# A change to a kernel

A Trainium2 kernel in raw Bass. Each change is traced through the code before it is run; then its result is given, and at the end why.

## The inputs

The reference program's inputs, by name, type and shape:

~~~text
r_dense: float32 [2048, 13]
r_sparse_idx: int32 [2048, 26]
L0_rec_emb_tables: float32 [26, 12500, 64]
L0_rec_dw1: float32 [13, 64]
L0_rec_db1: float32 [64]
L0_rec_dw2: float32 [64, 64]
L0_rec_db2: float32 [64]
L0_rec_ow1: float32 [2079, 512]
L0_rec_ob1: float32 [512]
L0_rec_ow2: float32 [512, 256]
L0_rec_ob2: float32 [256]
L0_rec_ow3: float32 [256, 128]
L0_rec_ob3: float32 [128]
L0_rec_ow4: float32 [128, 1]
L0_rec_ob4: float32 [1]
~~~

## The kernel

This version passes the check below.

~~~python
from contextlib import ExitStack
import numpy as np
import concourse.bass as bass
from concourse import mybir
F32 = mybir.dt.float32
I32 = mybir.dt.int32
U32 = mybir.dt.uint32
ALU = mybir.AluOpType
ACT = mybir.ActivationFunctionType
P = 128
GROUPS = [(0, 4), (4, 8), (8, 12), (12, 13)]
HALVES = [(0, 8), (8, 13)]
BATCH = 4
def kernel_body(
    nc: bass.Bass,
    dense_t: bass.AP,
    idx: bass.AP,
    first: bass.AP,
    table: bass.AP,
    dw1: bass.AP,
    dw2: bass.AP,
    ow1: bass.AP,
    ow1_pairs: bass.AP,
    ow2: bass.AP,
    ow3: bass.AP,
    ow4: bass.AP,
    biases: bass.AP,
    ident: bass.AP,
    out: bass.AP,
    V: int,
):
    ND, B = dense_t.shape
    D = dw1.shape[1]
    H1, H2, H3 = ow1.shape[1], ow2.shape[1], ow3.shape[1]
    TILES = B // P
    NF = idx.shape[2]
    NP = NF // 2
    SLOTS = NF + 1
    NDELTA = (SLOTS - 1) // 2
    NPAIR = SLOTS * NDELTA
    QUAD = 32
    PC = 3
    PR = ow1_pairs.shape[0] // PC
    M1, M2 = H1 // P, H2 // P
    CHUNK = 512
    RING = 4
    NG = len(GROUPS)
    N = BATCH * P
    BATCHES = TILES // BATCH
    SETS = P // QUAD
    HALF = QUAD // 2
    GCOLS = SETS * SLOTS
    assert PR * PC >= NPAIR + 1 and PR <= P and 2 * D == P and H3 == P and H1 == CHUNK and GROUPS[-1][1] == NP
    with ExitStack() as ctx:
        def sb(name, shape, dt=F32):
            return ctx.enter_context(nc.sbuf_tensor(name, shape, dt))
        def psum(name, shape):
            return ctx.enter_context(nc.psum_tensor(name, shape, F32))
        def sem(name):
            return ctx.enter_context(nc.semaphore(name))
        tr_ps = psum("tr_ps", [P, 2, CHUNK])
        gram_ps = psum("gram_ps", [P, SETS, CHUNK])
        l1_ps = psum("l1_ps", [P, CHUNK])
        top_ps = psum("top_ps", [P, CHUNK])
        first_sb = sb("first_sb", [P, 2, NF], I32)
        idx_raw = sb("idx_raw", [P, TILES, NF], I32)
        wrap = sb("wrap", [P, TILES, NF])
        idx_f = sb("idx_f", [P, TILES, NF])
        rows = sb("rows", [P, TILES, NF], U32)
        emb = sb("emb", [P, RING, NP, 2 * D])
        feat = [sb(f"feat{i}", [P, NP, P]) for i in range(3)]
        slots = [sb(f"slots{i}", [D, QUAD, SETS, QUAD]) for i in range(2)]
        gram_c = sb("gram_c", [P, QUAD, SLOTS])
        gram_b = sb("gram_b", [P, SLOTS + NDELTA, QUAD])
        pairs_b = sb("pairs_b", [P, PC * PR])
        pairs = sb("pairs", [PR, PC, P])
        dense_sb = sb("dense_sb", [ND, B])
        dense_h = sb("dense_h", [D, B])
        dense_e = sb("dense_e", [D, B])
        dw1_sb = sb("dw1_sb", [ND, D])
        dw2_sb = sb("dw2_sb", [D, D])
        w1_sb = sb("w1_sb", [P, NP, H1])
        w1d_sb = sb("w1d_sb", [D, H1])
        w1p_sb = sb("w1p_sb", [PR, PC, H1])
        w2_sb = sb("w2_sb", [P, M1, H2])
        w3_sb = sb("w3_sb", [P, M2, H3])
        w4_sb = sb("w4_sb", [P, 1])
        bias_sb = sb("bias_sb", [P, 6])
        ident_sb = sb("ident_sb", [P, P])
        h1 = sb("h1", [P, H1])
        h1t = [sb(f"h1t{i}", [P, M1, N]) for i in range(2)]
        h2 = sb("h2", [P, M2, N])
        h3 = sb("h3", [P, N])
        y = sb("y", [1, B])
        OB2, OB3, DB1, DB2, OB4 = 0, M2, M2 + 1, M2 + 2, M2 + 3
        first_in = sem("first_in")
        idx_in = sem("idx_in")
        dense_w_in = sem("dense_w_in")
        ident_in = sem("ident_in")
        w1_in = [sem(f"w1_in{n}") for n in range(NG)]
        w1x_in = sem("w1x_in")
        w234_in = sem("w234_in")
        gathered = [[sem(f"gathered{r}_{n}") for n in range(NG)] for r in range(RING)]
        out_stored = sem("out_stored")
        idx_step = sem("idx_step")
        rows_in = sem("rows_in")
        consts_in = sem("consts_in")
        dense1_done = sem("dense1_done")
        dense2_done = sem("dense2_done")
        dense_h_ready = sem("dense_h_ready")
        dense_e_ready = sem("dense_e_ready")
        transposed = sem("transposed")
        feat_act = sem("feat_act")
        feat_dve = sem("feat_dve")
        dense_slot = sem("dense_slot")
        slots_act = sem("slots_act")
        slots_dve = sem("slots_dve")
        gram_done = sem("gram_done")
        gram_act = sem("gram_act")
        gram_dve = sem("gram_dve")
        gram_turned = sem("gram_turned")
        gram_ext = sem("gram_ext")
        pairs_picked = sem("pairs_picked")
        pairs_turned = sem("pairs_turned")
        pairs_in = sem("pairs_in")
        l1_done = sem("l1_done")
        h1_ready = sem("h1_ready")
        h1_turned = sem("h1_turned")
        h1t_ready = sem("h1t_ready")
        l2_done = sem("l2_done")
        h2_act = sem("h2_act")
        h2_dve = sem("h2_dve")
        l3_done = sem("l3_done")
        h3_ready = sem("h3_ready")
        l4_done = sem("l4_done")
        y_ready = sem("y_ready")
        w1_dram = ow1[D:D + NP * P, :].rearrange("(k p) n -> p k n", p=P)
        block = ctx.enter_context(nc.Block())
        LAST = TILES + BATCH + 3
        def stage(t):
            b, s = divmod(t - BATCH - 2, BATCH)
            return (b, s) if 0 <= b < BATCHES else (None, None)
        @block.sync
        def _(sp):
            sp.dma_start(first_sb[:], first).then_inc(first_in, 16)
            sp.dma_start(ident_sb[:], ident).then_inc(ident_in, 16)
            for n, (a, b) in enumerate(GROUPS):
                sp.dma_start(w1_sb[:, a:b, :], w1_dram[:, a:b, :]).then_inc(w1_in[n], 16)
            sp.dma_start(w1d_sb[:], ow1[0:D, :]).then_inc(w1x_in, 16)
            sp.dma_start(w1p_sb[:], ow1_pairs.rearrange("(c r) n -> r c n", r=PR)).then_inc(w1x_in, 16)
            sp.dma_start(w2_sb[:], ow2.rearrange("(k p) n -> p k n", p=P)).then_inc(w234_in, 16)
            sp.dma_start(w3_sb[:], ow3.rearrange("(k p) n -> p k n", p=P)).then_inc(w234_in, 16)
            sp.dma_start(w4_sb[:], ow4).then_inc(w234_in, 16)
            sp.wait_ge(y_ready, BATCHES)
            sp.dma_start(out.rearrange("b o -> o b"), y[:]).then_inc(out_stored, 16)
            sp.wait_ge(out_stored, 16)
        @block.gpsimd
        def _(pool):
            for t in range(TILES):
                pool.wait_ge(rows_in, min(t, 1) + 1)
                if t >= 1:
                    pool.wait_ge(transposed, (t - 1) * NG + 2)
                for n, (a, b) in enumerate(GROUPS):
                    for c in range(2 * a, 2 * b):
                        pool.indirect_dma_start(
                            out=emb[:, t % RING, c // 2, c % 2 * D:(c % 2 + 1) * D], out_offset=None, in_=table,
                            in_offset=bass.IndirectOffsetOnAxis(ap=rows[:, t, c:c + 1], axis=0),
                        ).then_inc(gathered[t % RING][n], 16)
        @block.vector
        def _(dve):
            step = 0
            for a, b in ((0, 1), (1, TILES)):
                if a == 0:
                    dve.wait_ge(first_in, 16)
                    r = first_sb[:, 1:2, :]
                else:
                    dve.wait_ge(idx_in, 16)
                    r = idx_raw[:, a:b, :]
                w, f = wrap[:, a:b, :], idx_f[:, a:b, :]
                base = first_sb[:, 0:1, :].to_broadcast([P, b - a, NF])
                nc.vector.tensor_scalar(w, r, 0.0, float(V), ALU.is_lt, ALU.mult).then_inc(idx_step, 1)
                dve.wait_ge(idx_step, step + 1)
                nc.vector.scalar_tensor_tensor(out=f, in0=r, scalar=float(-V), in1=w,
                                               op0=ALU.max, op1=ALU.add).then_inc(idx_step, 1)
                dve.wait_ge(idx_step, step + 2)
                nc.vector.scalar_tensor_tensor(out=rows[:, a:b, :], in0=f, scalar=float(V - 1), in1=base,
                                               op0=ALU.min, op1=ALU.add).then_inc(rows_in, 1)
                step += 2
            for i in range(2):
                nc.vector.memset(slots[i][:, :, :, SLOTS:QUAD], 0.0).then_inc(consts_in, 1)
            nc.vector.memset(pairs_b[:, NPAIR:NPAIR + 1], 1.0).then_inc(consts_in, 1)
            nc.vector.memset(pairs_b[:, NPAIR + 1:PC * PR], 0.0).then_inc(consts_in, 1)
            dve.wait_ge(dense_w_in, 4 * 16)
            def evac_features(t, n):
                a, b = GROUPS[n]
                src = tr_ps[:, n % 2, 0:(b - a) * P].rearrange("p (k c) -> p k c", c=P)
                dve.wait_ge(transposed, t * NG + n + 1)
                nc.vector.tensor_copy(feat[t % 3][:, a:b, :], src).then_inc(feat_dve, 1)
            def odd_slots(t, h):
                a, b = HALVES[h]
                src = feat[t % 3][D:P, a:b, :].rearrange("p k (c i) -> p i c k", i=QUAD)
                dve.wait_ge(feat_act, 2 * t + h + 1)
                dve.wait_ge(feat_dve, 2 * t + h + 1)
                nc.vector.tensor_copy(slots[t % 2][:, :, :, NP + a:NP + b], src).then_inc(slots_dve, 1)
            def pairs_copy(t):
                dve.wait_ge(pairs_turned, t + 1)
                nc.vector.tensor_copy(pairs[:], tr_ps[0:PR, 0, 0:PC * P].rearrange(
                    "p (c b) -> p c b", b=P)).then_inc(pairs_in, 1)
            def hidden1_turn(t):
                dve.wait_ge(h1_turned, t + 1)
                c = t % BATCH * P
                nc.vector.tensor_copy(h1t[t // BATCH % 2][:, :, c:c + P],
                                      top_ps[:].rearrange("p (m b) -> p m b", b=P)).then_inc(h1t_ready, 1)
            def gram_copies(t, half):
                dve.wait_ge(gram_done, 2 * t + half + 1)
                for q in (2, 3):
                    src = gram_ps[q * QUAD:(q + 1) * QUAD, :, q * SLOTS:q * SLOTS + (SETS - 1) * GCOLS + SLOTS]
                    src = bass.AP(tensor=src.tensor, offset=src.offset,
                                  ap=[src.ap[0], [CHUNK, SETS], [GCOLS, SETS], [1, SLOTS]])
                    last = nc.vector.tensor_copy(
                        gram_c[q * QUAD:(q + 1) * QUAD, half * HALF:(half + 1) * HALF, :].rearrange(
                            "p (k r) g -> p k r g", r=SETS), src)
                last.then_inc(gram_dve, 1)
            def turn_gram(t):
                dve.wait_ge(gram_act, 2 * t + 2)
                dve.wait_ge(gram_dve, 2 * t + 2)
                nc.vector.transpose(gram_b[:, 0:SLOTS, :],
                                    gram_c[:].rearrange("p i g -> p g i")).then_inc(gram_turned, 1)
            def hidden2(b):
                dve.wait_ge(l2_done, b * M2 + 2)
                nc.vector.tensor_scalar(h2[:, 1, :], top_ps[:], bias_sb[:, OB2 + 1:OB2 + 2], 0.0,
                                        ALU.add, ALU.max).then_inc(h2_dve, 1)
            for t in range(LAST):
                if stage(t - 1)[1] == 1:
                    hidden2(stage(t - 1)[0])
                if 2 <= t < TILES + 2:
                    gram_copies(t - 2, 1)
                if t < TILES:
                    evac_features(t, 1)
                if 2 <= t < TILES + 2:
                    turn_gram(t - 2)
                if t < TILES:
                    evac_features(t, 3)
                if 3 <= t < TILES + 3:
                    hidden1_turn(t - 3)
                if 2 <= t < TILES + 2:
                    pairs_copy(t - 2)
                if 1 <= t < TILES + 1:
                    gram_copies(t - 1, 0)
                if t < TILES:
                    odd_slots(t, 0)
                    odd_slots(t, 1)
        @block.scalar
        def _(act):
            act.dma_start(idx_raw[:], idx).then_inc(idx_in, 16)
            act.dma_start(bias_sb[:], biases).then_inc(dense_w_in, 16)
            act.dma_start(dense_sb[:], dense_t).then_inc(dense_w_in, 16)
            act.dma_start(dw1_sb[:], dw1).then_inc(dense_w_in, 16)
            act.dma_start(dw2_sb[:], dw2).then_inc(dense_w_in, 16)
            act.wait_ge(dense_w_in, 4 * 16)
            for c in range(B // CHUNK):
                cols = slice(c * CHUNK, (c + 1) * CHUNK)
                act.wait_ge(dense1_done, c + 1)
                nc.scalar.activation(dense_h[:, cols], gram_ps[0:D, c, :], ACT.Relu,
                                     bias=bias_sb[0:D, DB1:DB1 + 1]).then_inc(dense_h_ready, 1)
            for c in range(B // CHUNK):
                cols = slice(c * CHUNK, (c + 1) * CHUNK)
                act.wait_ge(dense2_done, c + 1)
                nc.scalar.activation(dense_e[:, cols], gram_ps[0:D, c, :], ACT.Relu,
                                     bias=bias_sb[0:D, DB2:DB2 + 1]).then_inc(dense_e_ready, 1)
            act.wait_ge(dense_e_ready, B // CHUNK)
            def evac_features(t, n):
                a, b = GROUPS[n]
                src = tr_ps[:, n % 2, 0:(b - a) * P].rearrange("p (k c) -> p k c", c=P)
                act.wait_ge(transposed, t * NG + n + 1)
                nc.scalar.copy(feat[t % 3][:, a:b, :], src).then_inc(feat_act, 1)
            def even_slots(t, h):
                a, b = HALVES[h]
                src = feat[t % 3][0:D, a:b, :].rearrange("p k (c i) -> p i c k", i=QUAD)
                act.wait_ge(feat_act, 2 * t + h + 1)
                act.wait_ge(feat_dve, 2 * t + h + 1)
                nc.scalar.copy(slots[t % 2][:, :, :, a:b], src).then_inc(slots_act, 1)
            def gram_copies(t, half):
                act.wait_ge(gram_done, 2 * t + half + 1)
                for q in (0, 1):
                    src = gram_ps[q * QUAD:(q + 1) * QUAD, :, q * SLOTS:q * SLOTS + (SETS - 1) * GCOLS + SLOTS]
                    src = bass.AP(tensor=src.tensor, offset=src.offset,
                                  ap=[src.ap[0], [CHUNK, SETS], [GCOLS, SETS], [1, SLOTS]])
                    last = nc.scalar.copy(
                        gram_c[q * QUAD:(q + 1) * QUAD, half * HALF:(half + 1) * HALF, :].rearrange(
                            "p (k r) g -> p k r g", r=SETS), src)
                last.then_inc(gram_act, 1)
            def pick_pairs(t):
                act.wait_ge(gram_turned, t + 1)
                nc.scalar.copy(gram_b[:, SLOTS:SLOTS + NDELTA, SLOTS - NDELTA:SLOTS],
                               gram_b[:, 0:NDELTA, SLOTS - NDELTA:SLOTS]).then_inc(gram_ext, 1)
                act.wait_ge(gram_ext, t + 1)
                flat = gram_b[:].rearrange("p g f -> p (g f)")
                src = bass.AP(tensor=flat.tensor, offset=flat.offset + QUAD,
                              ap=[flat.ap[0], [QUAD + 1, SLOTS], [QUAD, NDELTA]])
                nc.scalar.copy(pairs_b[:, 0:NPAIR].rearrange("p (s d) -> p s d", d=NDELTA), src).then_inc(
                    pairs_picked, 1)
            def hidden1(t):
                act.wait_ge(l1_done, t + 1)
                nc.scalar.activation(h1[:], l1_ps[:], ACT.Relu).then_inc(h1_ready, 1)
            def hidden2(b):
                act.wait_ge(l2_done, b * M2 + 1)
                nc.scalar.activation(h2[:, 0, :], top_ps[:], ACT.Relu,
                                     bias=bias_sb[:, OB2:OB2 + 1]).then_inc(h2_act, 1)
            def hidden3(b):
                act.wait_ge(l3_done, b + 1)
                nc.scalar.activation(h3[:], top_ps[:], ACT.Relu,
                                     bias=bias_sb[:, OB3:OB3 + 1]).then_inc(h3_ready, 1)
            def result(b):
                act.wait_ge(l4_done, b + 1)
                nc.scalar.activation(y[0:1, b * N:(b + 1) * N], top_ps[0:1, :], ACT.Identity,
                                     bias=bias_sb[0:1, OB4:OB4 + 1]).then_inc(y_ready, 1)
            def dense_slots(t):
                nc.scalar.copy(slots[t % 2][:, :, :, NF], dense_e[:, t * P:(t + 1) * P].rearrange(
                    "p (c i) -> p i c", i=QUAD)).then_inc(dense_slot, 1)
            for t in range(LAST):
                if 3 <= t < TILES + 3:
                    hidden1(t - 3)
                b, s = stage(t - 1)
                if s == 0:
                    hidden2(b)
                elif s == 2:
                    hidden3(b)
                elif s == 3:
                    result(b)
                if 2 <= t < TILES + 2:
                    gram_copies(t - 2, 1)
                if t < TILES:
                    evac_features(t, 0)
                    evac_features(t, 2)
                if 2 <= t < TILES + 2:
                    pick_pairs(t - 2)
                if 1 <= t < TILES + 1:
                    gram_copies(t - 1, 0)
                if t < TILES:
                    dense_slots(t)
                    even_slots(t, 0)
                    even_slots(t, 1)
        @block.tensor
        def _(pe):
            pe.wait_ge(dense_w_in, 4 * 16)
            for c in range(B // CHUNK):
                nc.tensor.matmul(gram_ps[0:D, c, :], dw1_sb[:], dense_sb[:, c * CHUNK:(c + 1) * CHUNK],
                                 start=True, stop=True).then_inc(dense1_done, 1)
            for c in range(B // CHUNK):
                pe.wait_ge(dense_h_ready, c + 1)
                nc.tensor.matmul(gram_ps[0:D, c, :], dw2_sb[:], dense_h[:, c * CHUNK:(c + 1) * CHUNK],
                                 start=True, stop=True).then_inc(dense2_done, 1)
            pe.wait_ge(ident_in, 16)
            pe.wait_ge(consts_in, 4)
            pe.wait_ge(dense_e_ready, B // CHUNK)
            def transposes(t, n):
                a, b = GROUPS[n]
                if n == 0:
                    if t >= 3:
                        pe.wait_ge(pairs_in, t - 2)
                    elif t >= 1:
                        pe.wait_ge(feat_act, 2 * t)
                elif 2 * t + n // 2 > 0:
                    pe.wait_ge((feat_act, feat_dve)[n % 2], 2 * t + n // 2)
                pe.wait_ge(gathered[t % RING][n], (t // RING + 1) * 32 * (b - a))
                for k in range(a, b):
                    last = nc.tensor.transpose(tr_ps[:, n % 2, (k - a) * P:(k - a + 1) * P], emb[:, t % RING, k, :],
                                               ident_sb[:])
                last.then_inc(transposed, 1)
            def turn_pairs(t):
                pe.wait_ge(feat_act, 2 * min(t + 3, TILES))
                if t >= 1:
                    pe.wait_ge(pairs_in, t)
                pe.wait_ge(pairs_picked, t + 1)
                for c in range(PC):
                    mm = nc.tensor.transpose(tr_ps[0:PR, 0, c * P:(c + 1) * P],
                                             pairs_b[:, c * PR:(c + 1) * PR], ident_sb[:])
                mm.then_inc(pairs_turned, 1)
            def gram(t, half):
                if half == 0:
                    pe.wait_ge(dense_slot, t + 1)
                    pe.wait_ge(slots_act, 2 * t + 2)
                    pe.wait_ge(slots_dve, 2 * t + 2)
                if 2 * t + half > 0:
                    pe.wait_ge(gram_act, 2 * t + half)
                    pe.wait_ge(gram_dve, 2 * t + half)
                for i in range(half * HALF, (half + 1) * HALF):
                    k, r = i % HALF // SETS, i % SETS
                    mm = nc.tensor.matmul(gram_ps[:, k, r * GCOLS:(r + 1) * GCOLS], slots[t % 2][:, i].rearrange("p c f -> p (c f)"),
                                          slots[t % 2][:, i, :, 0:SLOTS],
                                          start=True, stop=True)
                mm.then_inc(gram_done, 1)
            def layer1_begins(t):
                if t >= 1:
                    pe.wait_ge(h1_ready, t)
                if t == 0:
                    pe.wait_ge(w1x_in, 32)
                    for s in w1_in:
                        pe.wait_ge(s, 16)
                pe.wait_ge(feat_act, 2 * t + 2)
                pe.wait_ge(feat_dve, 2 * t + 2)
                nc.tensor.matmul(l1_ps[:], dense_e[:, t * P:(t + 1) * P], w1d_sb[:], start=True, stop=False)
            def layer1(t, ks):
                for k in ks:
                    nc.tensor.matmul(l1_ps[:], feat[t % 3][:, k, :], w1_sb[:, k, :], start=False, stop=False)
            def layer1_pairs(t):
                pe.wait_ge(pairs_in, t + 1)
                for c in range(PC):
                    mm = nc.tensor.matmul(l1_ps[:], pairs[:, c, :], w1p_sb[:, c, :], start=False, stop=c == PC - 1)
                mm.then_inc(l1_done, 1)
            def turn_hidden1(t):
                pe.wait_ge(h1_ready, t + 1)
                if t >= 1:
                    pe.wait_ge(h1t_ready, t)
                b, s = stage(t + 2)
                if s is not None:
                    pe.wait_ge((h2_act, h2_dve, h3_ready, y_ready)[s], b + 1)
                for m in range(M1):
                    mm = nc.tensor.transpose(top_ps[:, m * P:(m + 1) * P], h1[:, m * P:(m + 1) * P], ident_sb[:])
                mm.then_inc(h1_turned, 1)
            def upper(t):
                b, s = stage(t)
                if t == BATCH + 2:
                    pe.wait_ge(w234_in, 48)
                pe.wait_ge(h1t_ready, min(t - 2, TILES))
                if s in (0, 1):
                    if s == 1:
                        pe.wait_ge(h2_act, b + 1)
                    for k in range(M1):
                        mm = nc.tensor.matmul(top_ps[:], w2_sb[:, k, s * P:(s + 1) * P], h1t[b % 2][:, k, :],
                                              start=(k == 0), stop=(k == M1 - 1))
                    mm.then_inc(l2_done, 1)
                elif s == 2:
                    pe.wait_ge(h2_act, b + 1)
                    pe.wait_ge(h2_dve, b + 1)
                    for k in range(M2):
                        mm = nc.tensor.matmul(top_ps[:], w3_sb[:, k, :], h2[:, k, :],
                                              start=(k == 0), stop=(k == M2 - 1))
                    mm.then_inc(l3_done, 1)
                else:
                    pe.wait_ge(h3_ready, b + 1)
                    nc.tensor.matmul(top_ps[0:1, :], w4_sb[:], h3[:], start=True, stop=True).then_inc(l4_done, 1)
            for t in range(LAST):
                if t < TILES:
                    transposes(t, 0)
                    transposes(t, 1)
                if 3 <= t < TILES + 3:
                    turn_hidden1(t - 3)
                if t < TILES:
                    transposes(t, 2)
                    transposes(t, 3)
                if 1 <= t < TILES + 1:
                    gram(t - 1, 0)
                if 2 <= t < TILES + 2:
                    turn_pairs(t - 2)
                    layer1_begins(t - 2)
                    layer1(t - 2, range(0, 4))
                if 1 <= t < TILES + 1:
                    gram(t - 1, 1)
                if 2 <= t < TILES + 2:
                    layer1(t - 2, range(4, NP))
                    layer1_pairs(t - 2)
                if stage(t)[0] is not None:
                    upper(t)
def pair_rows(slots, deltas, emb_of_slot):
    n = len(emb_of_slot)
    number = {}
    for f in range(n):
        for g in range(f + 1, n):
            number[f, g] = len(number)
    order = []
    for s in range(slots):
        for d in range(1, deltas + 1):
            f, g = emb_of_slot[s], emb_of_slot[(s + d) % slots]
            order.append(number[min(f, g), max(f, g)])
    return order
def kernel(**inputs):
    import numpy as _np
    import concourse.bacc as _bacc
    from concourse import mybir as _mybir
    from concourse.bass_utils import run_bass_kernel_spmd as _run
    x = {k.removeprefix("L0_rec_"): _np.asarray(v) for k, v in inputs.items()}
    NF, V, D = x["emb_tables"].shape
    B = x["r_dense"].shape[0]
    NP, SLOTS = NF // 2, NF + 1
    tiles = B // P
    idx = x["r_sparse_idx"].reshape(tiles, P, NF).transpose(1, 0, 2)
    emb_of_slot = [2 * k + 1 for k in range(NP)] + [2 * k + 2 for k in range(NP)] + [0]
    ow1_pairs = _np.zeros((3 * 118, x["ow1"].shape[1]), _np.float32)
    ow1_pairs[0:351] = x["ow1"][SLOTS * D:][_np.array(pair_rows(SLOTS, NF // 2, emb_of_slot))]
    ow1_pairs[351] = x["ob1"]
    biases = _np.zeros((P, 6), _np.float32)
    biases[:, 0:2] = x["ob2"].reshape(2, P).T
    biases[:, 2] = x["ob3"]
    biases[0:D, 3] = x["db1"]
    biases[0:D, 4] = x["db2"]
    biases[0, 5] = x["ob4"][0]
    base = _np.tile(_np.arange(NF, dtype=_np.int32) * V, (P, 1))
    arrays = {
        "dense_t_dram": x["r_dense"].T,
        "idx_dram": idx,
        "first_dram": _np.stack([base, idx[:, 0]], axis=1),
        "table_dram": x["emb_tables"].reshape(NF * V, D),
        "dw1_dram": x["dw1"],
        "dw2_dram": x["dw2"],
        "ow1_dram": x["ow1"],
        "ow1_pairs_dram": ow1_pairs,
        "ow2_dram": x["ow2"],
        "ow3_dram": x["ow3"],
        "ow4_dram": x["ow4"],
        "biases_dram": biases,
        "ident_dram": _np.eye(P, dtype=_np.float32),
    }
    arrays = {k: _np.ascontiguousarray(v) for k, v in arrays.items()}
    nc = _bacc.Bacc("TRN2", target_bir_lowering=False, num_devices=1)
    args = [nc.dram_tensor(k, a.shape, _mybir.dt.from_np(a.dtype), kind="ExternalInput").ap()
            for k, a in arrays.items()]
    args.append(nc.dram_tensor("out_dram", (B, 1), F32, kind="ExternalOutput").ap())
    kernel_body(nc, *args, V)
    r = _run(nc, [arrays], core_ids=[0])
    return r.results[0]["out_dram"]
~~~

## The check

Each version is built for the chip and then run in the instruction-level simulator with its race detector on. The run must end, and the outputs must be finite and agree with the reference within bounds. A version can fail by a data race, a semaphore race, a deadlock, NaN or inf, wrong values, a read of memory that it has not written, or a refusal by the build. The simulator fills memory that was never written with NaN and refuses most reads of bytes that still belong to an earlier tile.

## Change 1, to the kernel above

~~~diff
--- before.py
+++ after.py
@@ -10,7 +10,7 @@
 P = 128
 GROUPS = [(0, 4), (4, 8), (8, 12), (12, 13)]
 HALVES = [(0, 8), (8, 13)]
-BATCH = 4
+BATCHES = [(0, 4), (4, 8), (8, 12), (12, 15), (15, 16)]
 def kernel_body(
     nc: bass.Bass,
     dense_t: bass.AP,
@@ -45,12 +45,12 @@
     CHUNK = 512
     RING = 4
     NG = len(GROUPS)
-    N = BATCH * P
-    BATCHES = TILES // BATCH
+    N = max(b - a for a, b in BATCHES) * P
     SETS = P // QUAD
     HALF = QUAD // 2
     GCOLS = SETS * SLOTS
     assert PR * PC >= NPAIR + 1 and PR <= P and 2 * D == P and H3 == P and H1 == CHUNK and GROUPS[-1][1] == NP
+    assert TILES == BATCHES[-1][1] == 16
     with ExitStack() as ctx:
         def sb(name, shape, dt=F32):
             return ctx.enter_context(nc.sbuf_tensor(name, shape, dt))
@@ -60,20 +60,19 @@
             return ctx.enter_context(nc.semaphore(name))
         tr_ps = psum("tr_ps", [P, 2, CHUNK])
         gram_ps = psum("gram_ps", [P, SETS, CHUNK])
-        l1_ps = psum("l1_ps", [P, CHUNK])
-        top_ps = psum("top_ps", [P, CHUNK])
+        l1_ps = [psum(f"l1_ps{i}", [P, CHUNK]) for i in range(2)]
         first_sb = sb("first_sb", [P, 2, NF], I32)
         idx_raw = sb("idx_raw", [P, TILES, NF], I32)
         wrap = sb("wrap", [P, TILES, NF])
         idx_f = sb("idx_f", [P, TILES, NF])
         rows = sb("rows", [P, TILES, NF], U32)
         emb = sb("emb", [P, RING, NP, 2 * D])
-        feat = [sb(f"feat{i}", [P, NP, P]) for i in range(3)]
+        feat = [sb(f"feat{i}", [P, NP, P]) for i in range(2)]
         slots = [sb(f"slots{i}", [D, QUAD, SETS, QUAD]) for i in range(2)]
         gram_c = sb("gram_c", [P, QUAD, SLOTS])
-        gram_b = sb("gram_b", [P, SLOTS + NDELTA, QUAD])
-        pairs_b = sb("pairs_b", [P, PC * PR])
-        pairs = sb("pairs", [PR, PC, P])
+        gram_b = [sb(f"gram_b{i}", [P, SLOTS + NDELTA, QUAD]) for i in range(2)]
+        pairs_b = [sb(f"pairs_b{i}", [P, PC * PR]) for i in range(2)]
+        pairs = [sb(f"pairs{i}", [PR, PC, P]) for i in range(2)]
         dense_sb = sb("dense_sb", [ND, B])
         dense_h = sb("dense_h", [D, B])
         dense_e = sb("dense_e", [D, B])
@@ -87,7 +86,7 @@
         w4_sb = sb("w4_sb", [P, 1])
         bias_sb = sb("bias_sb", [P, 6])
         ident_sb = sb("ident_sb", [P, P])
-        h1 = sb("h1", [P, H1])
+        h1 = [sb(f"h1_{i}", [P, H1]) for i in range(2)]
         h1t = [sb(f"h1t{i}", [P, M1, N]) for i in range(2)]
         h2 = sb("h2", [P, M2, N])
         h3 = sb("h3", [P, N])
@@ -128,18 +127,23 @@
         h1_turned = sem("h1_turned")
         h1t_ready = sem("h1t_ready")
         l2_done = sem("l2_done")
-        h2_act = sem("h2_act")
-        h2_dve = sem("h2_dve")
         l3_done = sem("l3_done")
-        h3_ready = sem("h3_ready")
         l4_done = sem("l4_done")
-        y_ready = sem("y_ready")
+        upper_out = sem("upper_out")
         w1_dram = ow1[D:D + NP * P, :].rearrange("(k p) n -> p k n", p=P)
         block = ctx.enter_context(nc.Block())
-        LAST = TILES + BATCH + 3
+        LOOP = TILES - 1
         def stage(t):
-            b, s = divmod(t - BATCH - 2, BATCH)
-            return (b, s) if 0 <= b < BATCHES else (None, None)
+            b, s = divmod(t - 6, 4)
+            return (b, s) if b >= 0 else (None, None)
+        def upper_cols(b):
+            return (BATCHES[b][1] - BATCHES[b][0]) * P
+        def features_of(t):
+            if t == 12:
+                return [(11, 0, 14), (12, 0, 5)]
+            if t == 13:
+                return [(12, 5, 14), (13, 0, 10)]
+            return [(t - 1, 0, 14)] if t >= 1 else []
         @block.sync
         def _(sp):
             sp.dma_start(first_sb[:], first).then_inc(first_in, 16)
@@ -151,9 +155,10 @@
             sp.dma_start(w2_sb[:], ow2.rearrange("(k p) n -> p k n", p=P)).then_inc(w234_in, 16)
             sp.dma_start(w3_sb[:], ow3.rearrange("(k p) n -> p k n", p=P)).then_inc(w234_in, 16)
             sp.dma_start(w4_sb[:], ow4).then_inc(w234_in, 16)
-            sp.wait_ge(y_ready, BATCHES)
-            sp.dma_start(out.rearrange("b o -> o b"), y[:]).then_inc(out_stored, 16)
-            sp.wait_ge(out_stored, 16)
+            for b, (a, e) in enumerate(BATCHES):
+                sp.wait_ge(upper_out, 4 * b + 4)
+                sp.dma_start(out[a * P:e * P, :].rearrange("b o -> o b"), y[:, a * P:e * P]).then_inc(out_stored, 16)
+            sp.wait_ge(out_stored, 16 * len(BATCHES))
         @block.gpsimd
         def _(pool):
             for t in range(TILES):
@@ -188,29 +193,30 @@
                 step += 2
             for i in range(2):
                 nc.vector.memset(slots[i][:, :, :, SLOTS:QUAD], 0.0).then_inc(consts_in, 1)
-            nc.vector.memset(pairs_b[:, NPAIR:NPAIR + 1], 1.0).then_inc(consts_in, 1)
-            nc.vector.memset(pairs_b[:, NPAIR + 1:PC * PR], 0.0).then_inc(consts_in, 1)
+                nc.vector.memset(pairs_b[i][:, NPAIR:NPAIR + 1], 1.0).then_inc(consts_in, 1)
+                nc.vector.memset(pairs_b[i][:, NPAIR + 1:PC * PR], 0.0).then_inc(consts_in, 1)
             dve.wait_ge(dense_w_in, 4 * 16)
             def evac_features(t, n):
                 a, b = GROUPS[n]
                 src = tr_ps[:, n % 2, 0:(b - a) * P].rearrange("p (k c) -> p k c", c=P)
                 dve.wait_ge(transposed, t * NG + n + 1)
-                nc.vector.tensor_copy(feat[t % 3][:, a:b, :], src).then_inc(feat_dve, 1)
+                nc.vector.tensor_copy(feat[t % 2][:, a:b, :], src).then_inc(feat_dve, 1)
             def odd_slots(t, h):
                 a, b = HALVES[h]
-                src = feat[t % 3][D:P, a:b, :].rearrange("p k (c i) -> p i c k", i=QUAD)
+                src = feat[t % 2][D:P, a:b, :].rearrange("p k (c i) -> p i c k", i=QUAD)
                 dve.wait_ge(feat_act, 2 * t + h + 1)
                 dve.wait_ge(feat_dve, 2 * t + h + 1)
                 nc.vector.tensor_copy(slots[t % 2][:, :, :, NP + a:NP + b], src).then_inc(slots_dve, 1)
             def pairs_copy(t):
                 dve.wait_ge(pairs_turned, t + 1)
-                nc.vector.tensor_copy(pairs[:], tr_ps[0:PR, 0, 0:PC * P].rearrange(
+                nc.vector.tensor_copy(pairs[t % 2][:], tr_ps[0:PR, 0, 0:PC * P].rearrange(
                     "p (c b) -> p c b", b=P)).then_inc(pairs_in, 1)
             def hidden1_turn(t):
                 dve.wait_ge(h1_turned, t + 1)
-                c = t % BATCH * P
-                nc.vector.tensor_copy(h1t[t // BATCH % 2][:, :, c:c + P],
-                                      top_ps[:].rearrange("p (m b) -> p m b", b=P)).then_inc(h1t_ready, 1)
+                b = sum(t >= e for _, e in BATCHES)
+                c = (t - BATCHES[b][0]) * P
+                nc.vector.tensor_copy(h1t[b % 2][:, :, c:c + P],
+                                      l1_ps[t % 2][:].rearrange("p (m b) -> p m b", b=P)).then_inc(h1t_ready, 1)
             def gram_copies(t, half):
                 dve.wait_ge(gram_done, 2 * t + half + 1)
                 for q in (2, 3):
@@ -224,32 +230,56 @@
             def turn_gram(t):
                 dve.wait_ge(gram_act, 2 * t + 2)
                 dve.wait_ge(gram_dve, 2 * t + 2)
-                nc.vector.transpose(gram_b[:, 0:SLOTS, :],
+                if t >= 2:
+                    dve.wait_ge(pairs_picked, t - 1)
+                nc.vector.transpose(gram_b[t % 2][:, 0:SLOTS, :],
                                     gram_c[:].rearrange("p i g -> p g i")).then_inc(gram_turned, 1)
             def hidden2(b):
-                dve.wait_ge(l2_done, b * M2 + 2)
-                nc.vector.tensor_scalar(h2[:, 1, :], top_ps[:], bias_sb[:, OB2 + 1:OB2 + 2], 0.0,
-                                        ALU.add, ALU.max).then_inc(h2_dve, 1)
-            for t in range(LAST):
+                n = upper_cols(b)
+                dve.wait_ge(l2_done, 2 * b + 2)
+                nc.vector.tensor_scalar(h2[:, 1, 0:n], tr_ps[:, 1, 0:n], bias_sb[:, OB2 + 1:OB2 + 2], 0.0,
+                                        ALU.add, ALU.max).then_inc(upper_out, 1)
+            for t in range(LOOP):
                 if stage(t - 1)[1] == 1:
                     hidden2(stage(t - 1)[0])
-                if 2 <= t < TILES + 2:
+                if t >= 2:
                     gram_copies(t - 2, 1)
-                if t < TILES:
-                    evac_features(t, 1)
-                if 2 <= t < TILES + 2:
+                evac_features(t, 1)
+                if t >= 2:
                     turn_gram(t - 2)
-                if t < TILES:
-                    evac_features(t, 3)
-                if 3 <= t < TILES + 3:
+                if 3 <= t <= 12:
                     hidden1_turn(t - 3)
-                if 2 <= t < TILES + 2:
+                evac_features(t, 3)
+                if t >= 2:
                     pairs_copy(t - 2)
-                if 1 <= t < TILES + 1:
+                if t >= 1:
                     gram_copies(t - 1, 0)
-                if t < TILES:
-                    odd_slots(t, 0)
-                    odd_slots(t, 1)
+                odd_slots(t, 0)
+                odd_slots(t, 1)
+                if t in (12, 13):
+                    hidden1_turn(t - 2)
+            gram_copies(13, 1)
+            turn_gram(13)
+            hidden1_turn(12)
+            gram_copies(14, 0)
+            gram_copies(14, 1)
+            turn_gram(14)
+            evac_features(15, 1)
+            pairs_copy(13)
+            pairs_copy(14)
+            hidden1_turn(13)
+            evac_features(15, 3)
+            odd_slots(15, 0)
+            odd_slots(15, 1)
+            hidden1_turn(14)
+            hidden2(2)
+            gram_copies(15, 0)
+            gram_copies(15, 1)
+            turn_gram(15)
+            hidden2(3)
+            pairs_copy(15)
+            hidden1_turn(15)
+            hidden2(4)
         @block.scalar
         def _(act):
             act.dma_start(idx_raw[:], idx).then_inc(idx_in, 16)
@@ -273,10 +303,10 @@
                 a, b = GROUPS[n]
                 src = tr_ps[:, n % 2, 0:(b - a) * P].rearrange("p (k c) -> p k c", c=P)
                 act.wait_ge(transposed, t * NG + n + 1)
-                nc.scalar.copy(feat[t % 3][:, a:b, :], src).then_inc(feat_act, 1)
+                nc.scalar.copy(feat[t % 2][:, a:b, :], src).then_inc(feat_act, 1)
             def even_slots(t, h):
                 a, b = HALVES[h]
-                src = feat[t % 3][0:D, a:b, :].rearrange("p k (c i) -> p i c k", i=QUAD)
+                src = feat[t % 2][0:D, a:b, :].rearrange("p k (c i) -> p i c k", i=QUAD)
                 act.wait_ge(feat_act, 2 * t + h + 1)
                 act.wait_ge(feat_dve, 2 * t + h + 1)
                 nc.scalar.copy(slots[t % 2][:, :, :, a:b], src).then_inc(slots_act, 1)
@@ -292,35 +322,37 @@
                 last.then_inc(gram_act, 1)
             def pick_pairs(t):
                 act.wait_ge(gram_turned, t + 1)
-                nc.scalar.copy(gram_b[:, SLOTS:SLOTS + NDELTA, SLOTS - NDELTA:SLOTS],
-                               gram_b[:, 0:NDELTA, SLOTS - NDELTA:SLOTS]).then_inc(gram_ext, 1)
+                g = gram_b[t % 2]
+                nc.scalar.copy(g[:, SLOTS:SLOTS + NDELTA, SLOTS - NDELTA:SLOTS],
+                               g[:, 0:NDELTA, SLOTS - NDELTA:SLOTS]).then_inc(gram_ext, 1)
                 act.wait_ge(gram_ext, t + 1)
-                flat = gram_b[:].rearrange("p g f -> p (g f)")
+                flat = g[:].rearrange("p g f -> p (g f)")
                 src = bass.AP(tensor=flat.tensor, offset=flat.offset + QUAD,
                               ap=[flat.ap[0], [QUAD + 1, SLOTS], [QUAD, NDELTA]])
-                nc.scalar.copy(pairs_b[:, 0:NPAIR].rearrange("p (s d) -> p s d", d=NDELTA), src).then_inc(
+                nc.scalar.copy(pairs_b[t % 2][:, 0:NPAIR].rearrange("p (s d) -> p s d", d=NDELTA), src).then_inc(
                     pairs_picked, 1)
             def hidden1(t):
                 act.wait_ge(l1_done, t + 1)
-                nc.scalar.activation(h1[:], l1_ps[:], ACT.Relu).then_inc(h1_ready, 1)
+                nc.scalar.activation(h1[t % 2][:], l1_ps[t % 2][:], ACT.Relu).then_inc(h1_ready, 1)
             def hidden2(b):
-                act.wait_ge(l2_done, b * M2 + 1)
-                nc.scalar.activation(h2[:, 0, :], top_ps[:], ACT.Relu,
-                                     bias=bias_sb[:, OB2:OB2 + 1]).then_inc(h2_act, 1)
+                n = upper_cols(b)
+                act.wait_ge(l2_done, 2 * b + 1)
+                nc.scalar.activation(h2[:, 0, 0:n], tr_ps[:, 1, 0:n], ACT.Relu,
+                                     bias=bias_sb[:, OB2:OB2 + 1]).then_inc(upper_out, 1)
             def hidden3(b):
+                n = upper_cols(b)
                 act.wait_ge(l3_done, b + 1)
-                nc.scalar.activation(h3[:], top_ps[:], ACT.Relu,
-                                     bias=bias_sb[:, OB3:OB3 + 1]).then_inc(h3_ready, 1)
+                nc.scalar.activation(h3[:, 0:n], tr_ps[:, 1, 0:n], ACT.Relu,
+                                     bias=bias_sb[:, OB3:OB3 + 1]).then_inc(upper_out, 1)
             def result(b):
+                n, c = upper_cols(b), BATCHES[b][0] * P
                 act.wait_ge(l4_done, b + 1)
-                nc.scalar.activation(y[0:1, b * N:(b + 1) * N], top_ps[0:1, :], ACT.Identity,
-                                     bias=bias_sb[0:1, OB4:OB4 + 1]).then_inc(y_ready, 1)
+                nc.scalar.activation(y[0:1, c:c + n], tr_ps[0:1, 1, 0:n], ACT.Identity,
+                                     bias=bias_sb[0:1, OB4:OB4 + 1]).then_inc(upper_out, 1)
             def dense_slots(t):
                 nc.scalar.copy(slots[t % 2][:, :, :, NF], dense_e[:, t * P:(t + 1) * P].rearrange(
                     "p (c i) -> p i c", i=QUAD)).then_inc(dense_slot, 1)
-            for t in range(LAST):
-                if 3 <= t < TILES + 3:
-                    hidden1(t - 3)
+            for t in range(LOOP):
                 b, s = stage(t - 1)
                 if s == 0:
                     hidden2(b)
@@ -328,19 +360,44 @@
                     hidden3(b)
                 elif s == 3:
                     result(b)
-                if 2 <= t < TILES + 2:
+                if t >= 2:
                     gram_copies(t - 2, 1)
-                if t < TILES:
-                    evac_features(t, 0)
-                    evac_features(t, 2)
-                if 2 <= t < TILES + 2:
+                evac_features(t, 0)
+                evac_features(t, 2)
+                if t >= 2:
                     pick_pairs(t - 2)
-                if 1 <= t < TILES + 1:
+                if t >= 1:
                     gram_copies(t - 1, 0)
-                if t < TILES:
-                    dense_slots(t)
-                    even_slots(t, 0)
-                    even_slots(t, 1)
+                dense_slots(t)
+                even_slots(t, 0)
+                even_slots(t, 1)
+                if t >= 2:
+                    hidden1(t - 2)
+            gram_copies(13, 1)
+            pick_pairs(13)
+            gram_copies(14, 0)
+            gram_copies(14, 1)
+            pick_pairs(14)
+            hidden2(2)
+            evac_features(15, 0)
+            hidden1(13)
+            hidden1(14)
+            evac_features(15, 2)
+            dense_slots(15)
+            even_slots(15, 0)
+            even_slots(15, 1)
+            gram_copies(15, 0)
+            hidden3(2)
+            result(2)
+            gram_copies(15, 1)
+            hidden2(3)
+            pick_pairs(15)
+            hidden1(15)
+            hidden3(3)
+            result(3)
+            hidden2(4)
+            hidden3(4)
+            result(4)
         @block.tensor
         def _(pe):
             pe.wait_ge(dense_w_in, 4 * 16)
@@ -352,30 +409,29 @@
                 nc.tensor.matmul(gram_ps[0:D, c, :], dw2_sb[:], dense_h[:, c * CHUNK:(c + 1) * CHUNK],
                                  start=True, stop=True).then_inc(dense2_done, 1)
             pe.wait_ge(ident_in, 16)
-            pe.wait_ge(consts_in, 4)
+            pe.wait_ge(consts_in, 6)
             pe.wait_ge(dense_e_ready, B // CHUNK)
             def transposes(t, n):
                 a, b = GROUPS[n]
-                if n == 0:
-                    if t >= 3:
-                        pe.wait_ge(pairs_in, t - 2)
-                    elif t >= 1:
-                        pe.wait_ge(feat_act, 2 * t)
-                elif 2 * t + n // 2 > 0:
+                if 2 * t + n // 2 > 0:
                     pe.wait_ge((feat_act, feat_dve)[n % 2], 2 * t + n // 2)
+                if n == 0 and t >= 3:
+                    pe.wait_ge(pairs_in, min(t - 2, 13))
+                if n == 1 and stage(t - 1)[0] is not None:
+                    pe.wait_ge(upper_out, 4 * stage(t - 1)[0] + stage(t - 1)[1] + 1)
                 pe.wait_ge(gathered[t % RING][n], (t // RING + 1) * 32 * (b - a))
                 for k in range(a, b):
                     last = nc.tensor.transpose(tr_ps[:, n % 2, (k - a) * P:(k - a + 1) * P], emb[:, t % RING, k, :],
                                                ident_sb[:])
                 last.then_inc(transposed, 1)
-            def turn_pairs(t):
-                pe.wait_ge(feat_act, 2 * min(t + 3, TILES))
+            def turn_pairs(t, newest):
+                pe.wait_ge(feat_act, 2 * newest + 2)
                 if t >= 1:
                     pe.wait_ge(pairs_in, t)
                 pe.wait_ge(pairs_picked, t + 1)
                 for c in range(PC):
                     mm = nc.tensor.transpose(tr_ps[0:PR, 0, c * P:(c + 1) * P],
-                                             pairs_b[:, c * PR:(c + 1) * PR], ident_sb[:])
+                                             pairs_b[t % 2][:, c * PR:(c + 1) * PR], ident_sb[:])
                 mm.then_inc(pairs_turned, 1)
             def gram(t, half):
                 if half == 0:
@@ -391,78 +447,119 @@
                                           slots[t % 2][:, i, :, 0:SLOTS],
                                           start=True, stop=True)
                 mm.then_inc(gram_done, 1)
-            def layer1_begins(t):
-                if t >= 1:
-                    pe.wait_ge(h1_ready, t)
-                if t == 0:
-                    pe.wait_ge(w1x_in, 32)
-                    for s in w1_in:
-                        pe.wait_ge(s, 16)
-                pe.wait_ge(feat_act, 2 * t + 2)
-                pe.wait_ge(feat_dve, 2 * t + 2)
-                nc.tensor.matmul(l1_ps[:], dense_e[:, t * P:(t + 1) * P], w1d_sb[:], start=True, stop=False)
-            def layer1(t, ks):
-                for k in ks:
-                    nc.tensor.matmul(l1_ps[:], feat[t % 3][:, k, :], w1_sb[:, k, :], start=False, stop=False)
-            def layer1_pairs(t):
+            def features1(t, a, b):
+                for n in range(a, b):
+                    if n == 0:
+                        if t == 0:
+                            pe.wait_ge(w1x_in, 32)
+                            for w in w1_in:
+                                pe.wait_ge(w, 16)
+                        if t >= 2:
+                            pe.wait_ge(h1t_ready, t - 1)
+                        nc.tensor.matmul(l1_ps[t % 2][:], dense_e[:, t * P:(t + 1) * P], w1d_sb[:],
+                                         start=True, stop=False)
+                    else:
+                        if n in (1, 9):
+                            pe.wait_ge(feat_act, 2 * t + 1 + n // 9)
+                            pe.wait_ge(feat_dve, 2 * t + 1 + n // 9)
+                        nc.tensor.matmul(l1_ps[t % 2][:], feat[t % 2][:, n - 1, :], w1_sb[:, n - 1, :],
+                                         start=False, stop=False)
+            def pairs1(t):
                 pe.wait_ge(pairs_in, t + 1)
                 for c in range(PC):
-                    mm = nc.tensor.matmul(l1_ps[:], pairs[:, c, :], w1p_sb[:, c, :], start=False, stop=c == PC - 1)
+                    mm = nc.tensor.matmul(l1_ps[t % 2][:], pairs[t % 2][:, c, :], w1p_sb[:, c, :],
+                                          start=False, stop=c == PC - 1)
                 mm.then_inc(l1_done, 1)
             def turn_hidden1(t):
                 pe.wait_ge(h1_ready, t + 1)
-                if t >= 1:
-                    pe.wait_ge(h1t_ready, t)
-                b, s = stage(t + 2)
-                if s is not None:
-                    pe.wait_ge((h2_act, h2_dve, h3_ready, y_ready)[s], b + 1)
                 for m in range(M1):
-                    mm = nc.tensor.transpose(top_ps[:, m * P:(m + 1) * P], h1[:, m * P:(m + 1) * P], ident_sb[:])
+                    mm = nc.tensor.transpose(l1_ps[t % 2][:, m * P:(m + 1) * P], h1[t % 2][:, m * P:(m + 1) * P],
+                                             ident_sb[:])
                 mm.then_inc(h1_turned, 1)
-            def upper(t):
-                b, s = stage(t)
-                if t == BATCH + 2:
-                    pe.wait_ge(w234_in, 48)
-                pe.wait_ge(h1t_ready, min(t - 2, TILES))
+            def upper(b, s, newest):
+                n = upper_cols(b)
+                pe.wait_ge(feat_dve, 2 * newest + 2)
+                if b + s > 0:
+                    pe.wait_ge(upper_out, 4 * b + s)
+                if s == 0:
+                    pe.wait_ge(h1t_ready, BATCHES[b][1])
+                    if b == 0:
+                        pe.wait_ge(w234_in, 48)
                 if s in (0, 1):
-                    if s == 1:
-                        pe.wait_ge(h2_act, b + 1)
                     for k in range(M1):
-                        mm = nc.tensor.matmul(top_ps[:], w2_sb[:, k, s * P:(s + 1) * P], h1t[b % 2][:, k, :],
+                        mm = nc.tensor.matmul(tr_ps[:, 1, 0:n], w2_sb[:, k, s * P:(s + 1) * P], h1t[b % 2][:, k, 0:n],
                                               start=(k == 0), stop=(k == M1 - 1))
                     mm.then_inc(l2_done, 1)
                 elif s == 2:
-                    pe.wait_ge(h2_act, b + 1)
-                    pe.wait_ge(h2_dve, b + 1)
                     for k in range(M2):
-                        mm = nc.tensor.matmul(top_ps[:], w3_sb[:, k, :], h2[:, k, :],
+                        mm = nc.tensor.matmul(tr_ps[:, 1, 0:n], w3_sb[:, k, :], h2[:, k, 0:n],
                                               start=(k == 0), stop=(k == M2 - 1))
                     mm.then_inc(l3_done, 1)
                 else:
-                    pe.wait_ge(h3_ready, b + 1)
-                    nc.tensor.matmul(top_ps[0:1, :], w4_sb[:], h3[:], start=True, stop=True).then_inc(l4_done, 1)
-            for t in range(LAST):
-                if t < TILES:
-                    transposes(t, 0)
-                    transposes(t, 1)
-                if 3 <= t < TILES + 3:
+                    nc.tensor.matmul(tr_ps[0:1, 1, 0:n], w4_sb[:], h3[:, 0:n], start=True, stop=True).then_inc(l4_done, 1)
+            for t in range(LOOP - 1):
+                transposes(t, 0)
+                transposes(t, 1)
+                if 3 <= t <= 12:
                     turn_hidden1(t - 3)
-                if t < TILES:
-                    transposes(t, 2)
-                    transposes(t, 3)
-                if 1 <= t < TILES + 1:
+                transposes(t, 2)
+                transposes(t, 3)
+                if t >= 1:
                     gram(t - 1, 0)
-                if 2 <= t < TILES + 2:
-                    turn_pairs(t - 2)
-                    layer1_begins(t - 2)
-                    layer1(t - 2, range(0, 4))
-                if 1 <= t < TILES + 1:
-                    gram(t - 1, 1)
-                if 2 <= t < TILES + 2:
-                    layer1(t - 2, range(4, NP))
-                    layer1_pairs(t - 2)
+                if t >= 2:
+                    turn_pairs(t - 2, t)
+                    pairs1(t - 2)
+                for n, (u, a, b) in enumerate(features_of(t)):
+                    if n == 0:
+                        features1(u, a, a + 5)
+                        gram(t - 1, 1)
+                        features1(u, a + 5, b)
+                    else:
+                        turn_hidden1(t - 2)
+                        features1(u, a, b)
                 if stage(t)[0] is not None:
-                    upper(t)
+                    upper(*stage(t), t)
+            transposes(14, 0)
+            transposes(14, 1)
+            transposes(14, 2)
+            transposes(14, 3)
+            gram(13, 0)
+            turn_pairs(12, 14)
+            pairs1(12)
+            features1(13, 10, 14)
+            gram(13, 1)
+            turn_hidden1(12)
+            features1(14, 0, 7)
+            gram(14, 0)
+            features1(14, 7, 14)
+            gram(14, 1)
+            upper(2, 0, 14)
+            transposes(15, 0)
+            transposes(15, 1)
+            turn_pairs(13, 14)
+            pairs1(13)
+            turn_pairs(14, 14)
+            pairs1(14)
+            turn_hidden1(13)
+            features1(15, 0, 9)
+            transposes(15, 2)
+            transposes(15, 3)
+            features1(15, 9, 14)
+            turn_hidden1(14)
+            upper(2, 1, 15)
+            gram(15, 0)
+            upper(2, 2, 15)
+            upper(2, 3, 15)
+            gram(15, 1)
+            upper(3, 0, 15)
+            upper(3, 1, 15)
+            turn_pairs(15, 15)
+            pairs1(15)
+            upper(3, 2, 15)
+            turn_hidden1(15)
+            upper(3, 3, 15)
+            for s in range(4):
+                upper(4, s, 15)
 def pair_rows(slots, deltas, emb_of_slot):
     n = len(emb_of_slot)
     number = {}
~~~

### Trace

1. The hunks in order.
   - Batches become (0,4),(4,8),(8,12),(12,15),(15,16), with N = 512.
   - PSUM: `top_ps` goes and `l1_ps` becomes two banks.
   - SBUF: `feat` drops to two buffers; `gram_b`, `pairs_b`, `pairs` and `h1` become two each.
   - Semaphores: `h2_act`, `h2_dve`, `h3_ready`, `y_ready` become `upper_out`.
   - Helpers `stage`, `upper_cols` and `features_of` are new or changed.
   - SP stores the output per batch.
   - DVE: six constant memsets, parity indexing, a `pairs_picked` wait in `turn_gram`, an unrolled tail.
   - ACT: parity indexing, `hidden1` moved to the end of a trip, an unrolled tail.
   - PE: new waits in `transposes` and `turn_pairs`, features split from pairs, the upper layers in `tr_ps` bank 1, an unrolled tail from tile 14.

2. Space. PSUM: `tr_ps` 2, `gram_ps` 4, `l1_ps` 2, so 8 banks of 8. SBUF bytes per partition: index arrays 6864, `emb` 26624, `feat` 13312, `slots` 32768, `gram_c` 3456, `gram_b` 10240, `pairs_b` 2832, `pairs` 3072, dense arrays 24576, dense weights 512, layer-1 weights 34816, other weights, bias and identity 5660, `h1` 4096, `h1t` 16384, `h2` and `h3` 6144, `y` 8192. The sum is 199548, against about 212992 usable. It fits. Constants: 2 × 3 = 6 increments meet `pe.wait_ge(consts_in, 6)`.

3. Two `feat` buffers. Is `feat[t % 2]` still read when tile t lands? `features1(t-2, ...)` ends in PE trip t-1, before `transposes(t, 0)`. For t = 14, `features1(12, 5, 14)` is in trip 13. For t = 15, `features1(13, 10, 14)` comes before `transposes(15, 0)`. The slot copies of t-2 are covered by `pe.wait_ge(slots_act, 2 * t + 2)` and its DVE twin in `gram(t-2, 0)`, also earlier. Closed.

4. Layer-1 banks. `features1(t, 0, ...)` starts bank t%2 after `pe.wait_ge(h1t_ready, t - 1)`, so DVE has copied out tile t-2. Trip 12: pairs 10 close bank 0, features 11 fill bank 1, hidden 10 turns in bank 0, then features 12 wait for `h1t_ready` 11. DVE supplies that by `hidden1_turn(10)` at its trip's end. `h1[t%2]` is rewritten only after `l1_done` t+1, which follows the earlier turn through the same `h1t_ready` chain. In the tail, features 14 in bank 0 follow turn 12, while bank 1 holds features 13 until `pairs1(13)`. Closed.

5. `upper_out` has incrementers on ACT and DVE. Can they meet a wait in another order? `upper(b, s, newest)` waits for `4 * b + s` before it produces what the next incrementer needs, so the increments form one chain. SP's waits 4, 8, 12, 16, 20 follow it. `out_stored` is waited on only at its total, 80. Closed.

6. Bank 1 of `tr_ps`. `upper` waits for `feat_dve` 2·newest+2, so evacuation 3 is finished. `transposes(t+1, 1)` waits for the upper evacuation: at t = 15, stage(14) = (2,0) asks for 9, which ACT's `hidden2(2)` gives. `transposes(15, 3)` waits for `feat_dve` 31, and `upper(2, 1, 15)` then waits for 32 and 9. Closed.

7. Doubled pair buffers. `pick_pairs(t)` waits for `gram_turned` t+1, which depends on `gram(t, 1)`, issued after `turn_pairs(t-2)`. PE matmuls complete in program order by the Trainium skill's TensorE page, so `pairs_b[t%2]` is free. `turn_gram(t)` has its `pairs_picked` t-1 wait for `gram_b`. Closed.

8. Bank 0 of `tr_ps` in the loop. `turn_pairs(t - 2, t)` waits for `feat_act` 2t+2, so both ACT evacuations of the newest transposed tile are finished. At t = 13 that is 28. In the tail, `turn_pairs(12, 14)` waits for 30 after the four groups of tile 14, which is right.

9. Bank 0 around tile 15. The PE order is:
   - `upper(2, 0, 14)`
   - `transposes(15, 0)`, writing `tr_ps[:, 0, 0:512]`
   - `transposes(15, 1)`, writing bank 1
   - `turn_pairs(13, 14)`, writing `tr_ps[0:118, 0, 0:384]`

   The newest tile in bank 0 is now 15, yet the argument is 14. What makes the fourth wait for ACT's read of the second? `pe.wait_ge(feat_act, 2 * newest + 2)` asks for 30, reached at `evac_features(14, 2)`. `evac_features(15, 0)` is increment 31.

10. Could another wait carry the order? `pairs_in` 13 comes from DVE's `pairs_copy(12)`. `pairs_picked` 14 comes from ACT's `pick_pairs(13)`. ACT's tail runs `pick_pairs(13)`, `gram_copies(14, 0)`, `gram_copies(14, 1)`, `pick_pairs(14)`, `hidden2(2)`, `evac_features(15, 0)`, so that value precedes the read. `transposes(15, 1)` waits for `feat_dve` 30, `upper_out` 9 and its gathers; `upper_out` 9 is `hidden2(2)`, immediately before the read on ACT. None implies `feat_act` 31.

11. The read waits only for `transposed` 61, attached to the last transpose of `transposes(15, 0)`. PE meanwhile needs four short transposes before rewriting columns 0:384. ACT reads 512 columns per partition at one element per cycle. The write and the read share bytes and a bank with no ordering. By the Trainium skill's PSUM page, a TensorE write and a ScalarE read of one bank and quadrant at once is a collision. Tile 15's features 0 to 2 may also be replaced by pair values.

12. Does the program reach this point? PE needs `pairs_picked` 13 for `turn_pairs(12, 14)`, from ACT trip 14, whose gram inputs come from PE trip 13. `turn_hidden1(12)` needs `hidden1(12)`, at the end of ACT trip 14, fed by `pairs1(12)`. `features1(14, 0, 7)` needs `h1t_ready` 13, from DVE after `turn_gram(13)`, whose inputs are `gram(13, 1)` and ACT's copies. `gram(14, 1)` needs copies 29, available on both engines. No cycle arises.

13. The remaining places. `turn_pairs(14, 14)` repeats the stale threshold; its `pairs_in` 14 orders only DVE. DVE's `pairs_copy(13)` can also read bank 0 beside ACT's evacuation. `transposes(15, 2)` waits for 31, and `pairs1(14)` has already waited for `pairs_in` 15, so it is ordered. `hidden1_turn(15)` gives b = 4, c = 0 and h1t[0], free after DVE's `hidden2(2)`. `upper(3, 0, 15)` needs `h1t_ready` 15, supplied by `hidden1_turn(14)`.

14. Ranking. The only fault met is `turn_pairs(13, 14)` overwriting `tr_ps` bank 0 without waiting for `evac_features(15, 0)`. The missing order is certain on every schedule; wrong values depend on timing and would come later. The forecast is a data race in PSUM between PE and ACT.

Verdict before the run: it fails with a data race (chance of passing: 4 in 100).

### Result

The version failed with a data race.

~~~text
PsumBankConflict: PSUM bank conflict (core 0): PE WRITE(tr_ps) and the earlier Activation READ(tr_ps) both use PSUM bank 0, partitions 0-31, and nothing orders them: the earlier instruction is Activation instruction #199 and engine PE is only synchronized with Activation instructions through #198.
Prior Instruction I-2149 : ACT TensorCopy wait:S[transposed]>=61 out=[dt.float32@feat1_set:[[1664, 128], [1, 512]]] in=[dt.float32@tr_ps_set:[[1024, 128], [1, 512]]]  update:S[feat_act]++1
Current Instruction I-3671 :  PE Matmult wait:S[pairs_picked]>=14 out=[dt.float32@tr_ps_set:[[1024, 118], [1, 128]]] in=[dt.float32@ident_sb_set:[[128, 128], [1, 128]], dt.float32@pairs_b1_set:[[354, 128], [1, 118]]] start_tensor_calc=True stop_tensor_calc=True is_transpose=True tile_size=(128, 128) tile_position=(0, 0) 
~~~

## Trying a fix

Steps 9 to 11 found it: the Activation read I-2149, waiting for `transposed` 61, is `evac_features(15, 0)`; the PE write I-3671 is `turn_pairs(13, 14)`, held only to `feat_act` 30. PE needs 31 there; newest 15 would ask for 32 and deadlock. `turn_pairs(14, 14)` is covered too.

~~~diff
--- before.py
+++ after.py
@@ -537,4 +537,5 @@
             transposes(15, 0)
             transposes(15, 1)
+            pe.wait_ge(feat_act, 31)
             turn_pairs(13, 14)
             pairs1(13)
~~~

Increment 31 is `evac_features(15, 0)` itself, so the wait orders both later pair turns after that read. It cannot block: on ACT only `pick_pairs(14)` and `hidden2(2)` stand just before it, fed by `gram(14, 1)` and `upper(2, 0, 14)`, which PE issued earlier. `transposes(15, 2)` still meets `feat_act` 31 and the ordered `pairs_in` 15. The remaining risk is a second fault in the unrolled tail; tracing its waits found none. Chance of passing: 90 in 100.

The patched version passed the check.

The pass confirms that `pe.wait_ge(feat_act, 31)` closes the missing order, and no later check failed, though the patched version was not run on a chip. It cures the fault: PE really waits for the read. The wait is the least the tail needs, and it gives up only the unsafe overlap. `turn_pairs(14, 14)` still passes 14 and relies on standing after the wait; it was not tested alone.

## Why change 1 failed

The deciding rule is the Trainium skill's PSUM page: a TensorE write and a ScalarE read in one bank and quadrant at once collide, and colliding readers mostly get wrong data, so a chip would be exposed too. Before the change, `pe.wait_ge(feat_act, 2 * min(t + 3, TILES))` asked for 32 at t = 13, after all of tile 15's ACT evacuations.

The trace in hindsight. Steps 9 and 10 decided it: the threshold fell one increment short and no other wait made it up. Step 14 was wrong to call the overwrite the only fault met: as step 13 had said, DVE's read of bank 0 in `pairs_copy(13)` had no order against the ACT read in `evac_features(15, 0)` either. Step 13's further points, `turn_pairs(14, 14)` and `pairs_copy(13)` reading beside ACT's evacuation, were not shown by the failing run; in the patched version the one added wait stands before both turns and orders them. Its pass also settles, for the simulator only, the deadlock, `feat`, layer-1 bank and `upper_out` doubts.

To carry over. When a tail is unrolled so that only part of a tile's groups has been issued, recount every wait derived from a "newest tile" number. Here one new evacuation of the shared PSUM bank was outstanding, and the formula stopped one increment short.
